# Hand-scheduled five-engine kernel that fuses layernorm, a Mamba-style scan branch and a 32-expert top-8 MoE branch, software-pipelined over 16 sequences with raw semaphores

A Trainium2 kernel in raw Bass, reviewed for correctness before it was run.

## The reference

~~~python
import numpy as np
import jax
import jax.numpy as jnp
def _softmax(x, axis=-1):
    return jax.nn.softmax(x, axis=axis)
def _gelu(x):
    return jax.nn.gelu(x, approximate=True)
def _silu(x):
    return jax.nn.silu(x)
def _sigmoid(x):
    return jax.nn.sigmoid(x)
def _layernorm(x, axis=-1, eps=1e-05):
    m = jnp.mean(x, axis=axis, keepdims=True)
    v = jnp.var(x, axis=axis, keepdims=True)
    return (x - m) / jnp.sqrt(v + eps)
def _scatter_add(tgt, idx, src, axis=0):
    return tgt.at[idx].add(src)
def _segment_sum(src, seg, n):
    return jax.ops.segment_sum(src, seg, n)
kernel_name = 'mk_prb_d1_jaxref_r8_040e68'
def setup_inputs(seed: int=0):
    np.random.seed(seed)
    _w = jnp.asarray
    def _L0_attn_setup():
        import jax, jax.numpy as jnp
        import numpy as np
        from jax import lax
        B, L, H = (2, 128, 256)
        E, N, TR, K = (512, 16, 128, 4)
        key = jax.random.key(seed)
        ks = jax.random.split(key, 10)
        s = lambda d: 1.0 / np.sqrt(d)
        return {'input_states': jax.random.normal(ks[0], (B, L, H), jnp.float32), 'W_in': jax.random.normal(ks[1], (H, 2 * E), jnp.float32) * s(H), 'conv_kernel': jax.random.normal(ks[2], (E, 1, K), jnp.float32) * s(K), 'conv_bias': jax.random.normal(ks[3], (E,), jnp.float32) * 0.01, 'W_x': jax.random.normal(ks[4], (E, TR + 2 * N), jnp.float32) * s(E), 'W_dt': jax.random.normal(ks[5], (TR, E), jnp.float32) * s(TR), 'b_dt': jax.random.normal(ks[6], (E,), jnp.float32) * 0.01, 'W_out': jax.random.normal(ks[7], (E, H), jnp.float32) * s(E), 'A_log': jax.random.uniform(ks[8], (E, N), jnp.float32, 0.0, 2.0), 'D': jax.random.normal(ks[9], (E,), jnp.float32)}
    _L0_attn_in = _L0_attn_setup()
    def _L0_ffn_setup():
        import jax, jax.numpy as jnp
        import numpy as np
        B, S, H, E, K, I = (2, 128, 256, 32, 8, 96)
        key = jax.random.key(seed)
        ks = jax.random.split(key, 5)
        scaled = lambda k, shp, fan: jax.random.normal(k, shp, jnp.float32) * fan ** (-0.5)
        return {'hidden_states': jax.random.normal(ks[0], (B, S, H), jnp.float32), 'router_w': scaled(ks[1], (E, H), H), 'w_gate': scaled(ks[2], (E, H, I), H), 'w_up': scaled(ks[3], (E, H, I), H), 'w_down': scaled(ks[4], (E, I, H), I)}
    _L0_ffn_in = _L0_ffn_setup()
    _d = {'L0_attn_input_states': _L0_attn_in['input_states'], 'L0_attn_W_in': _L0_attn_in['W_in'], 'L0_attn_conv_kernel': _L0_attn_in['conv_kernel'], 'L0_attn_conv_bias': _L0_attn_in['conv_bias'], 'L0_attn_W_x': _L0_attn_in['W_x'], 'L0_attn_W_dt': _L0_attn_in['W_dt'], 'L0_attn_b_dt': _L0_attn_in['b_dt'], 'L0_attn_W_out': _L0_attn_in['W_out'], 'L0_attn_A_log': _L0_attn_in['A_log'], 'L0_attn_D': _L0_attn_in['D'], 'L0_ffn_router_w': _L0_ffn_in['router_w'], 'L0_ffn_w_gate': _L0_ffn_in['w_gate'], 'L0_ffn_w_up': _L0_ffn_in['w_up'], 'L0_ffn_w_down': _L0_ffn_in['w_down']}
    _x0 = _d['L0_attn_input_states']
    _d['L0_attn_input_states'] = jax.random.normal(jax.random.fold_in(jax.random.key(seed), 1), (16, 256, 256), dtype=_x0.dtype)
    del _x0
    return _d
def reference(L0_attn_input_states, L0_attn_W_in, L0_attn_conv_kernel, L0_attn_conv_bias, L0_attn_W_x, L0_attn_W_dt, L0_attn_b_dt, L0_attn_W_out, L0_attn_A_log, L0_attn_D, L0_ffn_router_w, L0_ffn_w_gate, L0_ffn_w_up, L0_ffn_w_down):
    def _L0_attn_ref(input_states, W_in, conv_kernel, conv_bias, W_x, W_dt, b_dt, W_out, A_log, D):
        import jax, jax.numpy as jnp
        import numpy as np
        from jax import lax
        B, L, H = (2, 128, 256)
        E, N, TR, K = (512, 16, 128, 4)
        b, l, _ = input_states.shape
        dtype = input_states.dtype
        proj = jnp.einsum('blh,he->bel', input_states, W_in)
        hidden, gate = jnp.split(proj, 2, axis=1)
        x = lax.conv_general_dilated(hidden, conv_kernel, window_strides=(1,), padding=((K - 1, K - 1),), feature_group_count=E)[..., :l]
        hidden = jax.nn.silu(x + conv_bias[None, :, None])
        hs_ble = hidden.transpose(0, 2, 1)
        ssm_p = jnp.einsum('ble,ed->bld', hs_ble, W_x)
        dt, Bm, Cm = jnp.split(ssm_p, [TR, TR + N], axis=-1)
        dts = jax.nn.softplus(jnp.einsum('blr,re->ble', dt, W_dt) + b_dt)
        A = -jnp.exp(A_log.astype(jnp.float32))
        dA = jnp.exp(dts[..., None] * A[None, None])
        dBu = dts[..., None] * Bm[:, :, None, :] * hs_ble[..., None]
        def step(state, inp):
            a, bu, c = inp
            state = a * state + bu
            y = jnp.einsum('ben,bn->be', state.astype(dtype), c)
            return (state, y)
        init = jnp.zeros((b, E, N), dtype=dtype)
        _, ys = lax.scan(step, init, (dA.transpose(1, 0, 2, 3), dBu.transpose(1, 0, 2, 3), Cm.transpose(1, 0, 2)))
        scan_out = ys.transpose(1, 2, 0)
        y = (scan_out + hidden * D[None, :, None]) * jax.nn.silu(gate)
        return jnp.einsum('bel,eh->blh', y, W_out)
    def _L0_ffn_ref(hidden_states, router_w, w_gate, w_up, w_down):
        import jax, jax.numpy as jnp
        import numpy as np
        B, S, H, E, K, I = (2, 128, 256, 32, 8, 96)
        Bq, Sq, Hd = hidden_states.shape
        x = hidden_states.reshape(-1, Hd)
        logits = x @ router_w.T
        probs = jax.nn.softmax(logits.astype(jnp.float32), axis=-1)
        rw, sel = jax.lax.top_k(probs, K)
        rw = rw / jnp.sum(rw, axis=-1, keepdims=True)
        rw = rw.astype(x.dtype)
        def body(acc, operand):
            e, wg, wu, wd = operand
            w_e = jnp.sum(jnp.where(sel == e, rw, jnp.zeros_like(rw)), axis=-1)
            h = jax.nn.silu(x @ wg) * (x @ wu)
            return (acc + h @ wd * w_e[:, None], None)
        acc0 = jnp.zeros_like(x)
        acc, _ = jax.lax.scan(body, acc0, (jnp.arange(E), w_gate, w_up, w_down))
        return acc.reshape(Bq, Sq, Hd)
    x = L0_attn_input_states
    xn = _layernorm(x, axis=-1)
    x = x + _L0_attn_ref(xn, L0_attn_W_in, L0_attn_conv_kernel, L0_attn_conv_bias, L0_attn_W_x, L0_attn_W_dt, L0_attn_b_dt, L0_attn_W_out, L0_attn_A_log, L0_attn_D) + _L0_ffn_ref(xn, L0_ffn_router_w, L0_ffn_w_gate, L0_ffn_w_up, L0_ffn_w_down)
    return x
_drawn_inputs = setup_inputs
def setup_inputs(seed=0):
    import zlib
    import numpy as np
    out = dict(_drawn_inputs(seed))
    spreads = {}
    factors = {'L0_attn_conv_bias': 8.0, 'L0_attn_b_dt': 22.201}
    for name, (base, spread) in spreads.items():
        noise = np.random.default_rng([zlib.crc32(name.encode()), seed]).standard_normal(out[name].shape)
        drawn = base * np.exp(spread * noise) if base else spread * noise
        out[name] = jnp.asarray(drawn.astype(out[name].dtype))
    for name, factor in factors.items():
        out[name] = (out[name] * factor).astype(out[name].dtype)
    return out
~~~

## The kernel

A first version; none has passed the check yet.

The kernel keeps all weights resident in SBUF and processes one 256-token sequence per block. While block i runs its 16 state scans and 12 expert-tile pairs, the front half of block i+1 (norm, router, convolution, gates, step sizes) is interleaved slot by slot on the same engines. Scan states are produced by Pool, decayed by ACT, scanned by DVE, transposed by PE and accumulated token-major with C. The tail of block i-1 (final transpose, gating, output projection, residual add) is folded into slots 0 to 2 of block i, and monotone semaphore counts provide the ordering.

~~~python
from contextlib import ExitStack
import concourse.bass as bass
from concourse import mybir
F32 = mybir.dt.float32
ALU = mybir.AluOpType
ACT = mybir.ActivationFunctionType
AX_X = mybir.AxisListType.X
P = 128
def build(nc, x_d, w_in_d, conv_k_d, conv_b_d, w_x_d, w_dt_d, b_dt_d, w_out_d, a_log_d, d_d,
          router_d, w_gate_d, w_up_d, w_down_d, out_d):
    BLOCKS, T, H = x_d.shape
    E, NS = a_log_d.shape
    TAPS = conv_k_d.shape[2]
    R = w_dt_d.shape[0]
    X, _, U = w_gate_d.shape
    TT, HT, ET = T // P, H // P, E // P
    UT = X * U // P
    PAIRS = UT // 2
    TOPK = 8
    assert (TT, HT, ET, R, NS) == (2, 2, 4, P, 16) and BLOCKS % 2 == 0 and UT == 24
    PAIR_AT = [s for s in range(NS) if s % 4 != 1]
    assert len(PAIR_AT) == PAIRS
    FRONT = ["xnT", "logits", "hid0", "hid1", "gate0", "gate1", "weightsT", "low", "C", "dt0", "dt1"]
    READER = {"logits": "V", "gate0": "V", "gate1": "V"}
    NA = sum(READER.get(k, "A") == "A" for k in FRONT)
    NV = len(FRONT) - NA
    FRONT_AT = {s + 1: k for s, k in enumerate(FRONT)}
    GROUP = 3
    GROUPS = PAIRS // GROUP
    BCH = 4
    PIECES = []
    for e in range(4):
        for t in range(3):
            lo, hi = max(e * U, t * P), min((e + 1) * U, (t + 1) * P)
            if lo < hi:
                PIECES.append((t, lo - t * P, hi - t * P, e))
    TRI = 2 * GROUP // 3
    with ExitStack() as ctx:
        def sb(name, shape):
            return ctx.enter_context(nc.sbuf_tensor(name, shape, F32))
        def pb(name, shape):
            return ctx.enter_context(nc.psum_tensor(name, shape, F32))
        def sem(name):
            return ctx.enter_context(nc.semaphore(name))
        w_gate = sb("w_gate", [P, HT, UT * P])
        w_up = sb("w_up", [P, HT, UT * P])
        w_down = sb("w_down", [P, UT, H])
        w_in = sb("w_in", [P, HT, 2 * E])
        w_x = sb("w_x", [P, ET, R + 2 * NS])
        w_dt = sb("w_dt", [P, E])
        w_out = sb("w_out", [P, ET, H])
        router = sb("router", [P, HT, X])
        router_rows = sb("router_rows", [X, H])
        ident = sb("ident", [P, P])
        neg_a = sb("neg_a", [P, ET, NS])
        conv_k = sb("conv_k", [P, ET, TAPS])
        conv_b = sb("conv_b", [P, ET])
        b_dt = sb("b_dt", [P, ET])
        d_half = sb("d_half", [P, ET])
        x_in = sb("x_in", [P, TT, H])
        stats = sb("stats", [P, TT, 6])
        moments = sb("moments", [P, TT, 2])
        var_eps = sb("var_eps", [P, TT])
        minus_half = sb("minus_half", [P, TT])
        eps = sb("eps", [P, TT])
        rstd = sb("rstd", [P, TT])
        xn = sb("xn", [P, TT, H])
        xnT = sb("xnT", [P, 2, HT, T])
        lmax = sb("lmax", [P, TT])
        logit = sb("logit", [P, TT, X])
        expl = sb("expl", [P, TT, X])
        top = sb("top", [P, TT, TOPK])
        rest = sb("rest", [P, TT, X])
        topsum = sb("topsum", [P, TT])
        inv = sb("inv", [P, TT])
        rw = sb("rw", [P, TT, X])
        rwT = sb("rwT", [X, T])
        hp = sb("hp", [P, ET, T + TAPS - 1])
        conv = sb("conv", [P, ET, T])
        tmp = sb("tmp", [P, ET, T])
        u2 = sb("u2", [P, 2, ET, T])
        gate2 = sb("gate2", [P, 2, ET, T])
        dt = sb("dt", [P, 2, ET, T])
        du2 = sb("du2", [P, 2, ET, T])
        low = sb("low", [P, T])
        bcT = sb("bcT", [2 * NS, T])
        c_tok = sb("c_tok", [P, 2, TT, 2 * NS])
        b_rep = sb("b_rep", [P, NS, T])
        rw_rep = sb("rw_rep", [P, 2, 2 * GROUP, T])
        decay = sb("decay", [P, 2, ET, T])
        state = sb("state", [P, 2, ET, T])
        acc = sb("acc", [P, TT, E])
        moe = sb("moe", [P, 3, 2, T])
        res = sb("res", [P, TT, H])
        pair_ps = pb("pair_ps", [P, 2, 2, 2, T])
        turn_ps = pb("turn_ps", [P, TT, E])
        out_ps = pb("out_ps", [P, TT, H])
        front_ps = pb("front_ps", [P, 2, T])
        rw_dram = nc.dram_tensor("rw_dram", [2, X, T], F32).ap()
        b_dram = nc.dram_tensor("b_dram", [2, NS, T], F32).ap()
        w_small_loaded = sem("w_small_loaded")
        w_front_loaded = sem("w_front_loaded")
        w_pair_loaded = sem("w_pair_loaded")
        w_late_loaded = sem("w_late_loaded")
        zeroed = sem("zeroed")
        started = sem("started")
        ident_ready = sem("ident_ready")
        router_turned = sem("router_turned")
        router_ready = sem("router_ready")
        a_exp = sem("a_exp")
        a_ready = sem("a_ready")
        x_loaded = sem("x_loaded")
        stats_ready = sem("stats_ready")
        moments_ready = sem("moments_ready")
        var_ready = sem("var_ready")
        rstd_ready = sem("rstd_ready")
        xn_ready = sem("xn_ready")
        front_filled = sem("front_filled")
        front_read_a = sem("front_read_a")
        front_read_v = sem("front_read_v")
        lmax_ready = sem("lmax_ready")
        expl_ready = sem("expl_ready")
        top_ready = sem("top_ready")
        rw_step = sem("rw_step")
        rw_ready = sem("rw_ready")
        rw_stored = sem("rw_stored")
        b_stored = sem("b_stored")
        gate_tanh = sem("gate_tanh")
        gate_ready = sem("gate_ready")
        conv_step = sem("conv_step")
        conv_tanh = sem("conv_tanh")
        u2_ready = sem("u2_ready")
        z_ready = sem("z_ready")
        nabs_ready = sem("nabs_ready")
        soft_step = sem("soft_step")
        dt_ready = sem("dt_ready")
        du_ready = sem("du_ready")
        b_loaded = [sem(f"b_loaded{c}") for c in range(NS // BCH)]
        rw_loaded = [sem(f"rw_loaded{g}") for g in range(2)]
        decay_ready = sem("decay_ready")
        b_ready = sem("b_ready")
        scanned = sem("scanned")
        turned = sem("turned")
        added = sem("added")
        pair_filled = sem("pair_filled")
        pair_tanh = sem("pair_tanh")
        pair_mul = sem("pair_mul")
        pair_ready = sem("pair_ready")
        pair_used = sem("pair_used")
        y_turned = sem("y_turned")
        y_step = sem("y_step")
        y_ready = sem("y_ready")
        out_filled = sem("out_filled")
        res_loaded = sem("res_loaded")
        res_ready = sem("res_ready")
        stored = sem("stored")
        def wait_alone(eng, signal, value):
            if not isinstance(value, int):
                eng.wait_ge(started, 1)
            eng.wait_ge(signal, value)
        def act_reads(k):
            return sum(READER.get(f, "A") == "A" for f in FRONT[:k])
        def blocks(eng, body):
            body(0, 0, True, False)
            with eng.Fori(0, (BLOCKS - 2) // 2) as g:
                body(2 * g + 1, 1, False, False)
                body(2 * g + 2, 0, False, False)
            body(BLOCKS - 1, 1, False, True)
        block = ctx.enter_context(nc.Block())
        @block.sync
        def _(sp):
            def tokens(dram, i):
                return dram[i, :, :] if isinstance(i, int) else dram[bass.ds(i, 1), :, :].rearrange("o t h -> (o t) h")
            def load_x(i):
                sp.dma_start(x_in[:, :, :], tokens(x_d, i).rearrange("(c p) h -> p c h", p=P)).then_inc(x_loaded, 16)
            def load_res(i):
                sp.dma_start(res[:, :, :], tokens(x_d, i).rearrange("(c p) h -> p c h", p=P)).then_inc(res_loaded, 16)
            def load_rw(i, q, group):
                for t, lo, hi, e in PIECES:
                    dst = rw_rep[lo:hi, group % 2, t::3, :]
                    first = group * TRI * 4 + e
                    src = rw_dram[q, first:first + 4 * (TRI - 1) + 1:4, :]
                    sp.dma_start(dst, src[None, :, :].broadcast_to([hi - lo, TRI, T])).then_inc(rw_loaded[group % 2], 16)
            def load_b(q, c):
                src = b_dram[q, c * BCH:(c + 1) * BCH, :]
                sp.dma_start(b_rep[:, c * BCH:(c + 1) * BCH, :], src[None, :, :].broadcast_to([P, BCH, T])).then_inc(b_loaded[c], 16)
            load_x(0)
            sp.dma_start(router_rows[:, :], router_d).then_inc(w_small_loaded, 16)
            sp.dma_start(neg_a[:, :, :], a_log_d.rearrange("(c p) n -> p c n", p=P)).then_inc(w_small_loaded, 16)
            sp.dma_start(conv_k[:, :, :], conv_k_d.rearrange("(c p) o k -> p c (o k)", p=P)).then_inc(w_small_loaded, 16)
            for dst, src in ((conv_b, conv_b_d), (b_dt, b_dt_d), (d_half, d_d)):
                sp.dma_start(dst[:, :], src.rearrange("(c p) -> p c", p=P), allow_slow_non_contiguous=True).then_inc(w_small_loaded, 16)
            sp.dma_start(w_in[:, :, :], w_in_d.rearrange("(k p) e -> p k e", p=P)).then_inc(w_front_loaded, 16)
            sp.dma_start(w_x[:, :, :], w_x_d.rearrange("(k p) e -> p k e", p=P)).then_inc(w_front_loaded, 16)
            sp.dma_start(w_dt[:, :], w_dt_d).then_inc(w_front_loaded, 16)
            for k in range(HT):
                for dst, src in ((w_gate, w_gate_d), (w_up, w_up_d)):
                    sp.dma_start(dst[:, k, :].rearrange("p (e i) -> p e i", e=X),
                                 src[:, k * P:(k + 1) * P, :].rearrange("e p i -> p e i")).then_inc(w_pair_loaded, 16)
            sp.dma_start(w_down[:, :, :], w_down_d.rearrange("e i h -> (e i) h").rearrange("(j p) h -> p j h", p=P)).then_inc(w_late_loaded, 16)
            sp.dma_start(w_out[:, :, :], w_out_d.rearrange("(k p) h -> p k h", p=P)).then_inc(w_late_loaded, 16)
            sp.wait_ge(xn_ready, 1)
            load_x(1)
            sp.wait_ge(rw_stored, 16)
            load_rw(0, 0, 0)
            load_rw(0, 0, 1)
            sp.wait_ge(b_stored, 16)
            for c in range(NS // BCH):
                load_b(0, c)
            def store(i):
                wait_alone(sp, res_ready, i + 1)
                sp.dma_start(tokens(out_d, i).rearrange("(c p) h -> p c h", p=P), res[:, :, :]).then_inc(stored, 16)
            def residual(i, first):
                if not first:
                    wait_alone(sp, stored, i * 16)
                load_res(i)
            def main(i, q, first, last):
                if not first:
                    store(i - 1)
                    residual(i, False)
                else:
                    residual(0, True)
                for group in (2, 3):
                    sp.wait_ge(pair_ready, i * PAIRS + (group - 1) * GROUP)
                    load_rw(i, q, group)
                if last:
                    return
                multiplied = i * PAIRS + 3 * GROUP
                if not isinstance(multiplied, int):
                    multiplied = sp.snap(multiplied)
                wait_alone(sp, rw_stored, (i + 2) * 16)
                sp.wait_ge(pair_ready, multiplied)
                load_rw(i + 1, 1 - q, 0)
                wait_alone(sp, b_stored, (i + 2) * 16)
                for c in range(NS // BCH):
                    sp.wait_ge(b_ready, i * NS + (c + 1) * BCH)
                    load_b(1 - q, c)
                sp.wait_ge(pair_ready, (i + 1) * PAIRS)
                load_rw(i + 1, 1 - q, 1)
            def prefetch(i):
                wait_alone(sp, xn_ready, i + 2)
                load_x(i + 2)
            main(0, 0, True, False)
            prefetch(0)
            with sp.Fori(0, (BLOCKS - 2) // 2 - 1) as g:
                for k in (1, 2):
                    main(2 * g + k, k % 2, False, False)
                    prefetch(2 * g + k)
            main(BLOCKS - 3, 1, False, False)
            prefetch(BLOCKS - 3)
            main(BLOCKS - 2, 0, False, False)
            main(BLOCKS - 1, 1, False, True)
            store(BLOCKS - 1)
            sp.wait_ge(stored, BLOCKS * 16)
            sp.wait_ge(rw_stored, BLOCKS * 16)
            sp.wait_ge(b_stored, BLOCKS * 16)
        @block.gpsimd
        def _(pool):
            pool.memset(minus_half[:, :], -0.5).then_inc(started, 1)
            pool.memset(eps[:, :], 1e-5).then_inc(started, 1)
            pool.memset(ident[:, :], 0.0).then_inc(zeroed, 1)
            pool.memset(hp[:, :, 0:TAPS - 1], 0.0).then_inc(zeroed, 1)
            pool.memset(decay[:, :, :, 0:1], 0.0).then_inc(zeroed, 1)
            pool.wait_ge(zeroed, 1)
            pool.affine_select(out=ident[:, :], in_=ident[:, :], compare_op=ALU.not_equal, fill=1.0, base=0,
                               pattern=[[-1, P]], channel_multiplier=1).then_inc(ident_ready, 1)
            def norm(i):
                pool.wait_ge(started, 2)
                pool.wait_ge(moments_ready, i + 1)
                pool.tensor_tensor(var_eps[:, :], moments[:, :, 1], eps[:, :], ALU.add).then_inc(var_ready, 1)
                pool.wait_ge(var_ready, i + 1)
                pool.tensor_tensor(rstd[:, :], var_eps[:, :], minus_half[:, :], ALU.pow).then_inc(rstd_ready, 1)
            def step_input(i, q):
                pool.wait_ge(dt_ready, i + 1)
                pool.tensor_tensor(du2[:, q, :, :], u2[:, q, :, :], dt[:, q, :, :], ALU.mult).then_inc(du_ready, 1)
            def state_input(i, q, n, m):
                if n == 0:
                    pool.wait_ge(du_ready, i + 1)
                if n % BCH == 0:
                    pool.wait_ge(b_loaded[n // BCH], (i + 1) * 16)
                if not (isinstance(i, int) and i == 0 and n < 2):
                    pool.wait_ge(turned, i * NS + n - 1)
                pool.tensor_tensor(state[:, m, :, :], du2[:, q, :, :],
                                   b_rep[:, n, :][:, None, :].broadcast_to([P, ET, T]), ALU.mult).then_inc(b_ready, 1)
            def weigh(i, p):
                if p % GROUP == 0:
                    group = p // GROUP
                    pool.wait_ge(rw_loaded[group % 2], (i * (GROUPS // 2) + group // 2 + 1) * 16 * len(PIECES))
                pool.wait_ge(pair_mul, i * PAIRS + p + 1)
                k = 2 * (p % GROUP)
                pool.tensor_tensor(moe[:, p % 3, :, :], moe[:, p % 3, :, :],
                                   rw_rep[:, (p // GROUP) % 2, k:k + 2, :], ALU.mult).then_inc(pair_ready, 1)
            norm(0)
            step_input(0, 0)
            state_input(0, 0, 0, 0)
            def main(i, q, first, last):
                for s in range(NS):
                    if s < NS - 1:
                        state_input(i, q, s + 1, (s + 1) % 2)
                    elif not last:
                        state_input(i + 1, 1 - q, 0, 0)
                    if s in PAIR_AT:
                        weigh(i, PAIR_AT.index(s))
                    if not last and s == 0:
                        norm(i + 1)
                    if not last and s == 13:
                        step_input(i + 1, 1 - q)
            blocks(pool, main)
        @block.scalar
        def _(act):
            act.wait_ge(w_small_loaded, 6 * 16)
            act.activation(neg_a[:, :, :], neg_a[:, :, :], ACT.Exp).then_inc(a_exp, 1)
            act.wait_ge(router_turned, 1)
            act.activation(router[:, :, :], front_ps[:, 0, 0:HT * X].rearrange("p (k e) -> p k e", k=HT), ACT.Copy).then_inc(router_ready, 1)
            def decays(i, q, n, m):
                if n == 0:
                    act.wait_ge(dt_ready, i + 1)
                if isinstance(i, int) and i == 0 and n < 2:
                    act.wait_ge(zeroed, 3)
                else:
                    act.wait_ge(scanned, i * NS + n - 1)
                for e in range(ET):
                    last = act.activation(decay[:, m, e, 1:T], dt[:, q, e, 1:T], ACT.Exp, scale=neg_a[:, e, n:n + 1])
                last.then_inc(decay_ready, 1)
            def pair(i, p):
                act.wait_ge(pair_filled, i * PAIRS + p + 1)
                if not (isinstance(i, int) and i == 0 and p < 3):
                    act.wait_ge(pair_used, i * PAIRS + p - 2)
                act.activation(moe[:, p % 3, :, :], pair_ps[:, p % 2, 0, :, :], ACT.Tanh, scale=0.5).then_inc(pair_tanh, 1)
            def front(k, i, q):
                name = FRONT[k]
                act.wait_ge(front_filled, i * len(FRONT) + k + 1)
                if name == "xnT":
                    act.activation(xnT[:, q, :, :], front_ps[:, :, :], ACT.Copy).then_inc(front_read_a, 1)
                elif name in ("hid0", "hid1"):
                    e = 2 * (name == "hid1")
                    if name == "hid0":
                        act.wait_ge(zeroed, 3)
                    if not (isinstance(i, int) and i == 0):
                        act.wait_ge(conv_step, i * 3)
                    act.activation(hp[:, e:e + 2, TAPS - 1:], front_ps[:, :, :], ACT.Copy).then_inc(front_read_a, 1)
                elif name in ("gate0", "gate1"):
                    e = 2 * (name == "gate1")
                    act.activation(gate2[:, q, e:e + 2, :], front_ps[:, :, :], ACT.Tanh, scale=0.5).then_inc(gate_tanh, 1)
                elif name == "weightsT":
                    if not (isinstance(i, int) and i == 0):
                        act.wait_ge(rw_stored, i * 16)
                    act.activation(rwT[:, :], front_ps[0:X, 0, :], ACT.Copy).then_inc(front_read_a, 1)
                    act.wait_ge(front_read_a, i * NA + act_reads(k) + 1)
                    act.dma_start(rw_dram[q, :, :], rwT[:, :]).then_inc(rw_stored, 16)
                elif name == "low":
                    if not (isinstance(i, int) and i == 0):
                        act.wait_ge(b_stored, i * 16)
                    act.activation(bcT[:, :], front_ps[0:2 * NS, 1, :], ACT.Copy, scale=0.5)
                    act.activation(low[:, :], front_ps[:, 0, :], ACT.Copy, scale=0.5).then_inc(front_read_a, 1)
                    act.wait_ge(front_read_a, i * NA + act_reads(k) + 1)
                    act.dma_start(b_dram[q, :, :], bcT[0:NS, :]).then_inc(b_stored, 16)
                elif name == "C":
                    act.activation(c_tok[:, q, :, :], front_ps[:, 0, 0:TT * 2 * NS].rearrange("p (t n) -> p t n", t=TT),
                                   ACT.Copy, scale=0.5).then_inc(front_read_a, 1)
                elif name in ("dt0", "dt1"):
                    e = 2 * (name == "dt1")
                    for j in range(2):
                        last = act.activation(conv[:, e + j, :], front_ps[:, j, :], ACT.Identity, bias=b_dt[:, e + j:e + j + 1])
                    last.then_inc(front_read_a, 1)
            def router_exp(i):
                act.wait_ge(lmax_ready, i * 2 + 2)
                act.activation(expl[:, :, :], logit[:, :, :], ACT.Exp).then_inc(expl_ready, 1)
            def conv_first(i):
                act.wait_ge(front_read_a, i * NA + act_reads(FRONT.index("hid1")) + 1)
                if not (isinstance(i, int) and i == 0):
                    act.wait_ge(dt_ready, i)
                for e in range(ET):
                    last = act.activation(conv[:, e, :], hp[:, e, 0:T], ACT.Identity, bias=conv_b[:, e:e + 1], scale=conv_k[:, e, 0:1])
                last.then_inc(z_ready, 1)
            def conv_silu(i):
                act.wait_ge(conv_step, i * 3 + 3)
                act.activation(tmp[:, :, :], conv[:, :, :], ACT.Tanh, scale=0.5).then_inc(conv_tanh, 1)
            def softplus(i):
                act.wait_ge(nabs_ready, i + 1)
                act.activation(tmp[:, :, :], tmp[:, :, :], ACT.Exp).then_inc(soft_step, 1)
                act.wait_ge(soft_step, 2 * i + 1)
                act.activation(tmp[:, :, :], tmp[:, :, :], ACT.Ln, bias=1.0).then_inc(soft_step, 1)
            def front_at(s, i, q):
                if s in FRONT_AT:
                    front(s - 1, i, q)
                if s == 3:
                    router_exp(i)
                if s == 4:
                    conv_first(i)
                if s == 6:
                    conv_silu(i)
                if s == 12:
                    softplus(i)
            for s in range(NS):
                front_at(s, 0, 0)
            decays(0, 0, 0, 0)
            def main(i, q, first, last):
                for s in range(NS):
                    if s < NS - 1:
                        decays(i, q, s + 1, (s + 1) % 2)
                    elif not last:
                        decays(i + 1, 1 - q, 0, 0)
                    if s in PAIR_AT:
                        pair(i, PAIR_AT.index(s))
                    if not last:
                        front_at(s, i + 1, 1 - q)
            blocks(act, main)
        @block.vector
        def _(dve):
            dve.wait_ge(a_exp, 1)
            dve.tensor_scalar(neg_a[:, :, :], neg_a[:, :, :], -1.0, None, ALU.mult).then_inc(a_ready, 1)
            dve.tensor_scalar(d_half[:, :], d_half[:, :], 0.5, None, ALU.mult).then_inc(a_ready, 1)
            def norm(i):
                dve.wait_ge(x_loaded, (i + 1) * 16)
                for c in range(TT):
                    last = dve.bn_stats(stats[:, c, :], x_in[:, c, :])
                last.then_inc(stats_ready, 1)
                wait_alone(dve, stats_ready, i + 1)
                for c in range(TT):
                    last = dve.bn_aggr(moments[:, c, :], stats[:, c, :])
                last.then_inc(moments_ready, 1)
            def normed(i):
                dve.wait_ge(rstd_ready, i + 1)
                if not (isinstance(i, int) and i == 0):
                    dve.wait_ge(front_filled, (i - 1) * len(FRONT) + 1)
                for c in range(TT):
                    last = dve.tensor_scalar(xn[:, c, :], x_in[:, c, :], moments[:, c, 0:1], rstd[:, c:c + 1],
                                             ALU.subtract, ALU.mult)
                last.then_inc(xn_ready, 1)
            def logits(i):
                ps = front_ps[:, 0, 0:TT * X].rearrange("p (t e) -> p t e", t=TT)
                dve.wait_ge(front_filled, i * len(FRONT) + FRONT.index("logits") + 1)
                dve.tensor_reduce(lmax[:, :], ps, AX_X, ALU.max).then_inc(lmax_ready, 1)
                dve.wait_ge(lmax_ready, 2 * i + 1)
                dve.tensor_tensor(logit[:, :, :], ps, lmax[:, :, None].broadcast_to([P, TT, X]), ALU.subtract).then_inc(lmax_ready, 1)
            def route(i):
                wait_alone(dve, expl_ready, i + 1)
                for c in range(TT):
                    last = dve.max(top[:, c, :], expl[:, c, :])
                last.then_inc(top_ready, 1)
                wait_alone(dve, top_ready, i + 1)
                for c in range(TT):
                    dve.match_replace(rest[:, c, :], top[:, c, :], expl[:, c, :], -1.0)
                dve.tensor_reduce(topsum[:, :], top[:, :, :], AX_X, ALU.add).then_inc(rw_step, 1)
                dve.wait_ge(rw_step, 3 * i + 1)
                dve.reciprocal(inv[:, :], topsum[:, :]).then_inc(rw_step, 1)
                dve.scalar_tensor_tensor(out=rest[:, :, :], in0=rest[:, :, :], scalar=0.0, in1=expl[:, :, :],
                                         op0=ALU.is_lt, op1=ALU.mult).then_inc(rw_step, 1)
                dve.wait_ge(rw_step, 3 * i + 3)
                if not (isinstance(i, int) and i == 0):
                    dve.wait_ge(front_filled, (i - 1) * len(FRONT) + FRONT.index("weightsT") + 1)
                dve.scalar_tensor_tensor(out=rw[:, :, :], in0=rest[:, :, :], scalar=0.5,
                                         in1=inv[:, :, None].broadcast_to([P, TT, X]), op0=ALU.mult, op1=ALU.mult).then_inc(rw_ready, 1)
            def gate(i, q, k):
                name = FRONT[k]
                e = 2 * (name == "gate1")
                dve.wait_ge(gate_tanh, 2 * i + e // 2 + 1)
                dve.scalar_tensor_tensor(out=gate2[:, q, e:e + 2, :], in0=gate2[:, q, e:e + 2, :], scalar=1.0,
                                         in1=front_ps[:, :, :], op0=ALU.add, op1=ALU.mult).then_inc(front_read_v, 1)
            def taps(i):
                dve.wait_ge(z_ready, i + 1)
                for k in range(1, TAPS):
                    if k > 1:
                        dve.wait_ge(conv_step, 3 * i + k - 1)
                    for e in range(ET):
                        last = dve.scalar_tensor_tensor(out=conv[:, e, :], in0=hp[:, e, k:k + T], scalar=conv_k[:, e, k:k + 1],
                                                        in1=conv[:, e, :], op0=ALU.mult, op1=ALU.add)
                    last.then_inc(conv_step, 1)
            def silu(i, q):
                dve.wait_ge(conv_tanh, i + 1)
                dve.scalar_tensor_tensor(out=u2[:, q, :, :], in0=tmp[:, :, :], scalar=1.0, in1=conv[:, :, :],
                                         op0=ALU.add, op1=ALU.mult).then_inc(u2_ready, 1)
            def minus_abs(i):
                dve.wait_ge(front_read_a, (i + 1) * NA)
                dve.scalar_tensor_tensor(out=tmp[:, :, :], in0=conv[:, :, :], scalar=-1.0, in1=conv[:, :, :],
                                         op0=ALU.mult, op1=ALU.min).then_inc(nabs_ready, 1)
            def steps(i, q):
                dve.wait_ge(soft_step, 2 * i + 2)
                dve.scalar_tensor_tensor(out=dt[:, q, :, :], in0=conv[:, :, :], scalar=0.0, in1=tmp[:, :, :],
                                         op0=ALU.max, op1=ALU.add).then_inc(dt_ready, 1)
            def scan(i, n, m):
                dve.wait_ge(decay_ready, i * NS + n + 1)
                dve.wait_ge(b_ready, i * NS + n + 1)
                h = state[:, m, :, :].rearrange("p e t -> p (e t)")
                dve.tensor_tensor_scan(h, decay[:, m, :, :].rearrange("p e t -> p (e t)"), h, 0.0,
                                       ALU.mult, ALU.add).then_inc(scanned, 1)
            def add_state(i, q, n):
                for c in range(TT):
                    dve.wait_ge(turned, i * NS + n + 1)
                    scale = c_tok[:, q, c, NS + n:NS + n + 1]
                    if n == 0:
                        if not (isinstance(i, int) and i == 0):
                            dve.wait_ge(y_turned, i)
                        last = dve.tensor_scalar(acc[:, c, :], turn_ps[:, c, :], scale, None, ALU.mult)
                    else:
                        dve.wait_ge(added, i * NS + n)
                        last = dve.scalar_tensor_tensor(out=acc[:, c, :], in0=turn_ps[:, c, :], scalar=scale,
                                                        in1=acc[:, c, :], op0=ALU.mult, op1=ALU.add)
                last.then_inc(added, 1)
            def pair(i, p):
                dve.wait_ge(pair_tanh, i * PAIRS + p + 1)
                m = moe[:, p % 3, :, :]
                dve.scalar_tensor_tensor(out=m, in0=m, scalar=1.0, in1=pair_ps[:, p % 2, 0, :, :],
                                         op0=ALU.add, op1=ALU.mult).then_inc(y_step, 1)
                dve.wait_ge(y_step, i * PAIRS + p + 1)
                dve.tensor_tensor(m, m, pair_ps[:, p % 2, 1, :, :], ALU.mult).then_inc(pair_mul, 1)
            def gated(i, q):
                dve.wait_ge(y_turned, i + 1)
                for e in range(ET):
                    last = dve.scalar_tensor_tensor(out=u2[:, q, e, :], in0=u2[:, q, e, :], scalar=d_half[:, e:e + 1],
                                                    in1=turn_ps[:, e // 2, (e % 2) * T:(e % 2 + 1) * T], op0=ALU.mult, op1=ALU.add)
                last.then_inc(y_ready, 1)
                dve.wait_ge(y_ready, 2 * i + 1)
                dve.scalar_tensor_tensor(out=u2[:, q, :, :], in0=u2[:, q, :, :], scalar=0.5, in1=gate2[:, q, :, :],
                                         op0=ALU.mult, op1=ALU.mult).then_inc(y_ready, 1)
            def total(i):
                dve.wait_ge(out_filled, i + 1)
                dve.wait_ge(res_loaded, (i + 1) * 16)
                dve.tensor_tensor(res[:, :, :], res[:, :, :], out_ps[:, :, :], ALU.add).then_inc(res_ready, 1)
            def front_at(s, i, q):
                if s == 0:
                    norm(i)
                    normed(i)
                if s == 2:
                    logits(i)
                if s == 3:
                    route(i)
                if s == 5:
                    taps(i)
                    gate(i, q, s - 1)
                if s == 6:
                    gate(i, q, s - 1)
                    silu(i, q)
                if s == 11:
                    minus_abs(i)
                if s == 12:
                    steps(i, q)
            for s in range(NS):
                front_at(s, 0, 0)
            def main(i, q, first, last):
                for s in range(NS):
                    scan(i, s, s % 2)
                    if s > 0:
                        add_state(i, q, s - 1)
                    elif not first:
                        add_state(i - 1, 1 - q, NS - 1)
                    if s == 1 and not first:
                        gated(i - 1, 1 - q)
                    if s in PAIR_AT:
                        pair(i, PAIR_AT.index(s))
                    if s == 2 and not first:
                        total(i - 1)
                    if not last:
                        front_at(s, i + 1, 1 - q)
            blocks(dve, main)
            end = BLOCKS - 1
            add_state(end, 1, NS - 1)
            gated(end, 1)
            total(end)
        @block.tensor
        def _(pe):
            pe.wait_ge(ident_ready, 1)
            pe.wait_ge(w_small_loaded, 6 * 16)
            for k in range(HT):
                last = pe.transpose(front_ps[:, 0, k * X:(k + 1) * X], router_rows[:, k * P:(k + 1) * P], ident[0:X, 0:X])
            last.then_inc(router_turned, 1)
            def front(k, i, q):
                name = FRONT[k]
                before = FRONT[k - 1]
                if not (isinstance(i, int) and i == 0 and k == 0):
                    if k == 0:
                        pe.wait_ge(front_read_a, i * NA)
                    elif before == "logits":
                        pe.wait_ge(lmax_ready, 2 * i + 2)
                    elif before in ("gate0", "gate1"):
                        pe.wait_ge(front_read_v, 2 * i + FRONT[:k].count("gate0") + FRONT[:k].count("gate1"))
                    else:
                        pe.wait_ge(front_read_a, i * NA + act_reads(k))
                else:
                    pe.wait_ge(router_ready, 1)
                if name == "xnT":
                    pe.wait_ge(xn_ready, i + 1)
                    for h in range(HT):
                        for c in range(TT):
                            last = pe.transpose(front_ps[:, h, c * P:(c + 1) * P], xn[:, c, h * P:(h + 1) * P], ident[:, :])
                elif name == "logits":
                    for c in range(TT):
                        for h in range(HT):
                            last = pe.matmul(front_ps[:, 0, c * X:(c + 1) * X], xnT[:, q, h, c * P:(c + 1) * P], router[:, h, :],
                                             start=(h == 0), stop=(h == HT - 1))
                elif name in ("hid0", "hid1", "gate0", "gate1"):
                    if isinstance(i, int) and i == 0:
                        pe.wait_ge(w_front_loaded, 3 * 16)
                    for j in range(2):
                        m = 2 * (k - FRONT.index("hid0")) + j
                        for h in range(HT):
                            last = pe.matmul(front_ps[:, j, :], w_in[:, h, m * P:(m + 1) * P], xnT[:, q, h, :],
                                             start=(h == 0), stop=(h == HT - 1))
                elif name == "weightsT":
                    pe.wait_ge(rw_ready, i + 1)
                    for c in range(TT):
                        last = pe.transpose(front_ps[0:X, 0, c * P:(c + 1) * P], rw[:, c, :], ident[:, :])
                elif name == "low":
                    pe.wait_ge(u2_ready, i + 1)
                    for e in range(ET):
                        last = pe.matmul(front_ps[:, 0, :], w_x[:, e, 0:R], u2[:, q, e, :], start=(e == 0), stop=(e == ET - 1))
                    for e in range(ET):
                        last = pe.matmul(front_ps[0:2 * NS, 1, :], w_x[:, e, R:R + 2 * NS], u2[:, q, e, :],
                                         start=(e == 0), stop=(e == ET - 1))
                elif name == "C":
                    for c in range(TT):
                        last = pe.matmul(front_ps[:, 0, c * 2 * NS:(c + 1) * 2 * NS], bcT[:, c * P:(c + 1) * P],
                                         ident[0:2 * NS, 0:2 * NS], start=True, stop=True)
                elif name in ("dt0", "dt1"):
                    for j in range(2):
                        m = 2 * (name == "dt1") + j
                        last = pe.matmul(front_ps[:, j, :], w_dt[:, m * P:(m + 1) * P], low[:, :], start=True, stop=True)
                last.then_inc(front_filled, 1)
            def turn(i, n, m):
                pe.wait_ge(scanned, i * NS + n + 1)
                if n > 0:
                    pe.wait_ge(added, i * NS + n)
                elif not (isinstance(i, int) and i == 0):
                    pe.wait_ge(y_ready, 2 * i)
                for c in range(TT):
                    for e in range(ET):
                        last = pe.transpose(turn_ps[:, c, e * P:(e + 1) * P], state[:, m, e, c * P:(c + 1) * P], ident[:, :])
                last.then_inc(turned, 1)
            def turn_y(i):
                pe.wait_ge(added, (i + 1) * NS)
                for e in range(ET):
                    for c in range(TT):
                        at = (e % 2) * T + c * P
                        last = pe.transpose(turn_ps[:, e // 2, at:at + P], acc[:, c, e * P:(e + 1) * P], ident[:, :])
                last.then_inc(y_turned, 1)
            def pair_in(i, q, p):
                if isinstance(i, int) and i == 0 and p == 0:
                    pe.wait_ge(w_pair_loaded, 4 * 16)
                if not (isinstance(i, int) and i == 0 and p < 2):
                    pe.wait_ge(pair_mul, i * PAIRS + p - 1)
                for which, w in ((0, w_gate), (1, w_up)):
                    for j in range(2):
                        t = 2 * p + j
                        for h in range(HT):
                            last = pe.matmul(pair_ps[:, p % 2, which, j, :], w[:, h, t * P:(t + 1) * P], xnT[:, q, h, :],
                                             start=(h == 0), stop=(h == HT - 1))
                last.then_inc(pair_filled, 1)
            def pair_out(i, p):
                if isinstance(i, int) and i == 0 and p == 0:
                    pe.wait_ge(w_late_loaded, 2 * 16)
                pe.wait_ge(pair_ready, i * PAIRS + p + 1)
                if p == 0 and not (isinstance(i, int) and i == 0):
                    pe.wait_ge(res_ready, i)
                for j in range(2):
                    for c in range(TT):
                        last = pe.matmul(out_ps[:, c, :], moe[:, p % 3, j, c * P:(c + 1) * P], w_down[:, 2 * p + j, :],
                                         start=(p == 0 and j == 0 and c == 0), stop=False, skip_group_check=True)
                last.then_inc(pair_used, 1)
            def project_y(i, q):
                pe.wait_ge(y_ready, 2 * i + 2)
                for e in range(ET):
                    for c in range(TT):
                        last = pe.matmul(out_ps[:, c, :], u2[:, q, e, c * P:(c + 1) * P], w_out[:, e, :],
                                         start=False, stop=(e == ET - 1), skip_group_check=True)
                last.then_inc(out_filled, 1)
            for k in range(len(FRONT)):
                front(k, 0, 0)
            def main(i, q, first, last):
                for s in range(NS):
                    if s == 1 and not first:
                        turn_y(i - 1)
                    if s in PAIR_AT:
                        p = PAIR_AT.index(s)
                        pair_in(i, q, p)
                        if p >= 2:
                            pair_out(i, p - 2)
                        elif not first:
                            pair_out(i - 1, PAIRS - 2 + p)
                    if s == 2 and not first:
                        project_y(i - 1, 1 - q)
                    if s > 0:
                        turn(i, s - 1, (s - 1) % 2)
                    elif not first:
                        turn(i - 1, NS - 1, 1)
                    if not last and s in FRONT_AT:
                        front(s - 1, i + 1, 1 - q)
            blocks(pe, main)
            end = BLOCKS - 1
            turn(end, NS - 1, 1)
            pair_out(end, PAIRS - 2)
            pair_out(end, PAIRS - 1)
            turn_y(end)
            project_y(end, 1)
_INS = ['L0_attn_input_states', 'L0_attn_W_in', 'L0_attn_conv_kernel', 'L0_attn_conv_bias', 'L0_attn_W_x',
        'L0_attn_W_dt', 'L0_attn_b_dt', 'L0_attn_W_out', 'L0_attn_A_log', 'L0_attn_D', 'L0_ffn_router_w',
        'L0_ffn_w_gate', 'L0_ffn_w_up', 'L0_ffn_w_down']
def kernel(**inputs):
    import numpy as _np
    import concourse.bacc as _bacc
    from concourse import mybir as _mybir
    from concourse.bass_utils import run_bass_kernel_spmd as _run
    nc = _bacc.Bacc("TRN2", target_bir_lowering=False, num_devices=1)
    arrays, args = {}, []
    for name in _INS:
        a = _np.ascontiguousarray(inputs[name])
        arrays[f"in_{name}_dram"] = a
        args.append(nc.dram_tensor(f"in_{name}_dram", a.shape, _mybir.dt.from_np(a.dtype), kind="ExternalInput").ap())
    shape = inputs['L0_attn_input_states'].shape
    args.append(nc.dram_tensor("out_0_dram", shape, _mybir.dt.float32, kind="ExternalOutput").ap())
    build(nc, *args)
    r = _run(nc, [arrays], core_ids=[0])
    return r.results[0]["out_0_dram"]
~~~

## The check

The check is the build for the chip, then a run in the instruction-level simulator with its race detector on. The run must end, and the outputs must be finite and agree with the reference within bounds. The ways it can end:

A. it passes
B. a data race: two accesses to the same memory (SBUF, PSUM or DRAM) that nothing orders, a PSUM bank conflict among them
C. a semaphore race: a wait that different increments can meet, or an increment or clear that is not ordered with a wait and can change what the wait sees
D. deadlock or hang: instructions wait on each other for ever, whether the build finds the cycle, the simulator stops, or the run times out
E. NaN or inf turns up in an output or on the way
F. wrong values: finite, but they differ from the reference by more than the check allows
G. a read of memory that was never written or still holds another tile's data, or an access out of bounds
H. the build refuses the kernel: no space, an operand or instruction that the hardware rules do not allow, or a check of the builder such as low-precision accumulation
I. the chip stops the program with an error

## The review, before the run

**Capacity.** The SBUF tensors total about 208,200 bytes per partition. The Trainium skill's SBUF page leaves about 208 KiB (212,992 bytes), so they fit narrowly. PSUM takes 4+2+1+1 = 8 banks exactly. There are 60 semaphores.

**Front bank (`front_ps`).** Each `front(k)` on PE waits for the reader of step k-1. The `act_reads` counts come out right (xnT 1, hid0 2, hid1 3, weightsT 4, low 5, C 6, dt0 7, dt1 8 = `NA`). The logits step is guarded by `lmax_ready` 2i+2 and the gates by `front_read_v`. Safe.

**Pairs.** `pair_ps[p%2]` is refilled after `pair_mul` i*12+p-1, and `moe[p%3]` after `pair_used` i*12+p-2. Both equal the last reader's count. Safe.

**Routing weights.** There are six pieces, so a group adds 96 to `rw_loaded`. Waits of (2i+group//2+1)*96 match, and each buffer is reloaded only after `pair_ready` covers its last use. `b_rep` chunks have their own semaphores and wait for `b_ready`. The `rw_dram` and `b_dram` halves are rewritten two blocks later, after their loads were consumed. Safe.

**Scan buffers.** `state[m]` waits for `turned` i*16+n-1 and `decay[m]` for `scanned` i*16+n-1, both meaning step n-2. Decay column 0 stays zero, which resets the flattened scan at each channel tile. ACT never waits for `a_ready`, but `dt_ready` comes from a later DVE instruction, so `neg_a` is ordered.

**Numerics.** `u2` and `gate2` carry a factor 2. The 0.5 scales on `low`, `bcT`, `c_tok`, `d_half` and the final gating cancel it. Softplus and the left-padded convolution match the reference. In `out_ps` only the first matmul has `start`, so the other half of the bank overwrites on cleared bits, as the Trainium skill's PSUM page describes.

**Least trusted: `turn_ps` at the block boundary.** It holds the state transposes and also the result of `turn_y`, which `gated` reads. The two engines' orders in slot 1 of any block after the first are:

- PE: `turn_y(i - 1)`, then `turn(i, 0, 0)`. With n = 0 the latter executes `pe.wait_ge(y_ready, 2 * i)`, so that `gated(i-1)` has finished reading the bank.
- DVE: `scan(i, 1, 1)`, then `add_state(i, q, 0)`, and only then `if s == 1 and not first: gated(i - 1, 1 - q)`.

With i = 1:

- `turned` reaches 15 in block 0 and 16 from `turn(0, 15, 1)` in slot 0 of block 1.
- `add_state(1, q, 0)` waits for `turned` >= 17, which only `turn(1, 0, 0)` can supply.
- `turn(1, 0, 0)` waits for `y_ready` >= 2. Only `gated` increments `y_ready`, and `gated(0)` brings it to 2.
- `gated(0)` sits behind `add_state(1, q, 0)` in the same in-order DVE stream.

PE waits for DVE and DVE waits for PE. No other increment of either semaphore exists, and DVE has no path around its wait.

The other engines stop behind them. Pool's `state_input(1, q, 2, 0)` needs `turned` 17. SP's `store(0)` needs `res_ready` 1 from `total(0)` in DVE slot 2. ACT stops at `decays(1, q, 4, 0)`, which needs `scanned` 19.

Block 0 escapes because `not first` skips `gated` and the integer test skips the `y_ready` wait. The PE wait itself is necessary, since dropping it would overwrite the bank under `gated`. The repair is on DVE: issue `gated(i - 1, 1 - q)` before `add_state(i, q, 0)` in slot 1.

**What could come earlier.** A build refusal is possible: Pool `ALU.pow` in `tensor_tensor`, the tight SBUF, or register-valued waits. No unordered access was found in the prologue or block 0. Same-engine reads after writes on DVE and ACT all pass through a semaphore.

Chances: A 2%, B 3%, C 2%, D 86%, E 1%, F 1%, G 1%, H 3%, I 1%.

Forecast: D.

## The result

The version deadlocked.

~~~text
DeadlockException: Deadlock detected!
simulate(): machine quiescent with 23 timeline(s) still parked — deadlock:
  core 0 I-1131: parked on SemWait { wait: SyncWait { sync_type: semaphore, id: 117, ant_name: Some("front_filled"), wait_mode: sem_ge_reg, wait_value: None, wait_reg: Some("Activation_tmp_1128") }, receive_overhead_ns: 8 }
  core 0 I-1133: parked on DeviceAcquire { device: Engine { engine: Activation, component: WAIT_STAGE }, role: OTHER, parts: DeviceParts { mask: 65535, mode: 0 } }
  core 0 I-2110: parked on SemWait { wait: SyncWait { sync_type: semaphore, id: 146, ant_name: Some("turned"), wait_mode: sem_ge_reg, wait_value: None, wait_reg: Some("DVE_tmp_2060") }, receive_overhead_ns: 11 }
  core 0 I-3475: parked on DeviceAcquire { device: Engine { engine: PE, component: WAIT_STAGE }, role: OTHER, parts: DeviceParts { mask: 65535, mode: 0 } }
  core 0 I-3475: parked on SemWait { wait: SyncWait { sync_type: semaphore, id: 155, ant_name: Some("y_ready"), wait_mode: sem_ge_reg, wait_value: None, wait_reg: Some("PE_tmp_3472") }, receive_overhead_ns: 29 }
  core 0 I-3476: parked on DeviceAcquire { device: Engine { engine: PE, component: WAIT_STAGE }, role: OTHER, parts: DeviceParts { mask: 65535, mode: 0 } }
  core 0 I-3477: parked on DeviceAcquire { device: Engine { engine: PE, component: WAIT_STAGE }, role: OTHER, parts: DeviceParts { mask: 65535, mode: 0 } }
  core 0 I-3478: parked on DeviceAcquire { device: Engine { engine: PE, component: WAIT_STAGE }, role: OTHER, parts: DeviceParts { mask: 65535, mode: 0 } }
  core 0 I-3479: parked on DeviceAcquire { device: Engine { engine: PE, component: WAIT_STAGE }, role: OTHER, parts: DeviceParts { mask: 65535, mode: 0 } }
  core 0 I-3480: parked on DeviceAcquire { device: Engine { engine: PE, component: WAIT_STAGE }, role: OTHER, parts: DeviceParts { mask: 65535, mode: 0 } }
  core 0 I-3481: parked on DeviceAcquire { device: Engine { engine: PE, component: WAIT_STAGE }, role: OTHER, parts: DeviceParts { mask: 65535, mode: 0 } }
  core 0 I-3482: parked on DeviceAcquire { device: Engine { engine: PE, component: WAIT_STAGE }, role: OTHER, parts: DeviceParts { mask: 65535, mode: 0 } }
  core 0 I-4814: parked on SemWait { wait: SyncWait { sync_type: semaphore, id: 158, ant_name: Some("res_ready"), wait_mode: sem_ge_reg, wait_value: None, wait_reg: Some("SP_tmp_137") }, receive_overhead_ns: 0 }
  core 0 I-545: parked on SemWait { wait: SyncWait { sync_type: semaphore, id: 146, ant_name: Some("turned"), wait_mode: sem_ge_reg, wait_value: None, wait_reg: Some("Pool_tmp_542") }, receive_overhead_ns: 35 }
[cut]
~~~

## The repair

A later version passed the same check. Against the failing version:

~~~diff
--- before.py
+++ after.py
@@ -214,7 +214,11 @@
                 if not first:
                     wait_alone(sp, stored, i * 16)
                 load_res(i)
-            def main(i, q, first, last):
+            def main(i, q, first, last, ahead):
+                if ahead:
+                    sp.wait_ge(x_loaded, (i + 2) * 16)
+                    sp.wait_ge(xn_ready, i + 2)
+                    load_x(i + 2)
                 if not first:
                     store(i - 1)
                     residual(i, False)
@@ -225,11 +229,8 @@
                     load_rw(i, q, group)
                 if last:
                     return
-                multiplied = i * PAIRS + 3 * GROUP
-                if not isinstance(multiplied, int):
-                    multiplied = sp.snap(multiplied)
                 wait_alone(sp, rw_stored, (i + 2) * 16)
-                sp.wait_ge(pair_ready, multiplied)
+                sp.wait_ge(pair_ready, i * PAIRS + 3 * GROUP)
                 load_rw(i + 1, 1 - q, 0)
                 wait_alone(sp, b_stored, (i + 2) * 16)
                 for c in range(NS // BCH):
@@ -237,19 +238,13 @@
                     load_b(1 - q, c)
                 sp.wait_ge(pair_ready, (i + 1) * PAIRS)
                 load_rw(i + 1, 1 - q, 1)
-            def prefetch(i):
-                wait_alone(sp, xn_ready, i + 2)
-                load_x(i + 2)
-            main(0, 0, True, False)
-            prefetch(0)
+            main(0, 0, True, False, True)
             with sp.Fori(0, (BLOCKS - 2) // 2 - 1) as g:
-                for k in (1, 2):
-                    main(2 * g + k, k % 2, False, False)
-                    prefetch(2 * g + k)
-            main(BLOCKS - 3, 1, False, False)
-            prefetch(BLOCKS - 3)
-            main(BLOCKS - 2, 0, False, False)
-            main(BLOCKS - 1, 1, False, True)
+                main(2 * g + 1, 1, False, False, True)
+                main(2 * g + 2, 0, False, False, True)
+            main(BLOCKS - 3, 1, False, False, True)
+            main(BLOCKS - 2, 0, False, False, False)
+            main(BLOCKS - 1, 1, False, True, False)
             store(BLOCKS - 1)
             sp.wait_ge(stored, BLOCKS * 16)
             sp.wait_ge(rw_stored, BLOCKS * 16)
@@ -541,12 +536,12 @@
             def main(i, q, first, last):
                 for s in range(NS):
                     scan(i, s, s % 2)
+                    if s == 1 and not first:
+                        gated(i - 1, 1 - q)
                     if s > 0:
                         add_state(i, q, s - 1)
                     elif not first:
                         add_state(i - 1, 1 - q, NS - 1)
-                    if s == 1 and not first:
-                        gated(i - 1, 1 - q)
                     if s in PAIR_AT:
                         pair(i, PAIR_AT.index(s))
                     if s == 2 and not first:
~~~

## Which parts matter

Each of these was run through the same check:

- only the part of the repair at lines 228 to 232 (from `multiplied = i * PAIRS + 3 * GROUP`) of the failing version: deadlocked, as before
- only the part of the repair at lines 544 to 544 (from `if s > 0:`) of the failing version: failed with a data race ("RaceCondition: Single-core race (core 0) / READ(u2) without proper synchronization with prior op WRITE(u2) which is DVE instruction #158, but this READ is only synchronized with DVE instructions through #155. / Prior Instruction I-2127 : DVE TensorScalarPtr wait:S[y_turned]>=R[DVE_tmp_2056] out=[dt.float32@u2_set:[[2048, 128], [1, 256]]] in=[dt.float32@u2_set:[[2048, 128], [1, 256]], dt.float32@d_half_set:[[4, 128], [1, 1]], dt.float32@turn_ps_set:[[1024, 128], [1, 256]]] op0=AluOpType.mult reverse0=False op1=AluOpType.add reverse1=False apply_transpose=")
- only the part of the repair at lines 548 to 549 (from `if s == 1 and not first:`) of the failing version: deadlocked, as before
- the repair without its part at lines 228 to 232 (from `multiplied = i * PAIRS + 3 * GROUP`) of the failing version: passed the check
- the repair without its part at lines 544 to 544 (from `if s > 0:`) of the failing version: deadlocked, as before
- the repair without its part at lines 548 to 549 (from `if s == 1 and not first:`) of the failing version: failed with a data race ("RaceCondition: Single-core race (core 0) / READ(u2) without proper synchronization with prior op WRITE(u2) which is DVE instruction #158, but this READ is only synchronized with DVE instructions through #155. / Prior Instruction I-2129 : DVE TensorScalarPtr wait:S[y_turned]>=R[DVE_tmp_2058] out=[dt.float32@u2_set:[[2048, 128], [1, 256]]] in=[dt.float32@u2_set:[[2048, 128], [1, 256]], dt.float32@d_half_set:[[4, 128], [1, 1]], dt.float32@turn_ps_set:[[1024, 128], [1, 256]]] op0=AluOpType.mult reverse0=False op1=AluOpType.add reverse1=False apply_transpose=")

## Why

**The fault.** The cycle lies between DVE and PE in slot 1 of a block that has a predecessor.

On DVE, `main` runs `scan(i, s, s % 2)`, then `add_state(i, q, s - 1)`, and only then `if s == 1 and not first:` with `gated(i - 1, 1 - q)`. On PE, slot 1 runs `turn_y(i - 1)` and then `turn(i, s - 1, (s - 1) % 2)`. That `turn` has n = 0, so it executes `pe.wait_ge(y_ready, 2 * i)`.

**Counting it out.** Block 0 is emitted with i as a plain integer and `first` true, so it skips both `gated` and the `y_ready` wait. Block 1 is `body(2 * g + 1, 1, False, False)` with g = 0.

- Slot 0: PE's `turn(0, 15, 1)` brings `turned` to 16. DVE's `add_state(0, 1 - q, 15)` brings `added` to 16.
- Slot 1, PE: `turn_y(0)` needs `added` 16, passes, and raises `y_turned` to 1. Then `turn(1, 0, 0)` parks on `y_ready` >= 2.
- Slot 1, DVE: `scan(1, 1, 1)` passes. Then `add_state(1, q, 0)` parks on `turned` >= 17.

Only `turn(1, 0, 0)` can raise `turned` to 17. Only `gated` increments `y_ready`, and `gated(0)` stands behind the parked `add_state`. Each engine therefore waits for an instruction that lies behind the other's wait.

**Matching the message.** The tool prints no wait values, but each semaphore name fits this trip.

- DVE is on `turned` and PE on `y_ready`, with further PE instructions queued in its wait stage.
- Pool is on `turned`: slot 1 opens with `state_input(1, q, 2, 0)`, which needs 17.
- SP is on `res_ready`: `store(0)` needs `total(0)`, which is in DVE slot 2.
- ACT is on `front_filled`: in slot 1 its `front(0, 2, ...)` needs 23, and PE issues that fill after the parked `turn`.

**The repair.** It moves `gated(i - 1, 1 - q)` ahead of `add_state` (line 544) and deletes the later call (lines 548 to 549). From other engines `gated(0)` waits only for `y_turned` 1, which `turn_y(0)` supplies before PE's wait. It raises `y_ready` to 2, `turn(1, 0, 0)` runs, `turned` reaches 17, and `add_state(1, q, 0)` follows. The PE wait, which protects `turn_ps` while `gated` reads it, is kept. This cures the cycle and does not hide it.

Both halves of the move are needed.

- Deleting alone, or the repair without the insertion, leaves no `gated` in the blocks, so `y_ready` never reaches 2. Both runs deadlocked.
- Inserting alone, or the repair without the deletion, runs `gated` twice, and both runs raced on `u2`. The numbers fit: if the first call ends at DVE #155 and `add_state` takes #156 and #157, the second call starts at #158. A reader waiting for `y_ready` >= 2, as `project_y` does, is ordered only through #155. The printed message does not name the reader, so that last step is inferred.

The `multiplied` / `snap` lines have nothing to do with the fault: alone they deadlocked, and the repair without them passed.

**Not settled.** The SP changes that replace `prefetch` with `ahead` were never isolated. They cannot break the cycle, because the increments that the two parked waits lack are those of PE and DVE in the cycle itself. By the code the old `prefetch` also completes in time, so the two-line move should suffice, but the move alone was not run.

## On a chip

The kernel would hang on a chip too, since two in-order instruction streams each wait for a semaphore count that only a later instruction of the other supplies. This rests on the code and on the Trainium skill's "Debugging Trainium Hangs", which lists an unsatisfiable set of semaphore waits as a cause of kernel hangs and `NRT_TIMEOUT` as one form of the failed execute.

## The review in hindsight

The review named the fault, the two engines, the counts 17 and 2, and the move of `gated` that the passing version makes. The deciding step was to write PE's and DVE's slot 1 side by side in code order, at the first block where `not first` holds, and to ask for each wait which single instruction could satisfy it. Treating `turn_ps` as one PSUM tensor with two uses, state transposes and the final turned y, led to that place.

The account of ACT was wrong: "ACT stops at `decays(1, q, 4, 0)`, which needs `scanned` 19." The tool shows ACT on `front_filled`. ACT's slot 1 ends with `front_at(s, i + 1, 1 - q)`, and `FRONT_AT` maps slot 1 to step 0. ACT therefore waits for `front_filled` 23, which PE issues only after its parked `turn(1, 0, 0)`. The `decays` in slot 3 is never reached. The review followed ACT's decay waits and skipped its front steps. The verdict does not depend on this.

## What to carry to other kernels

When a software-pipelined kernel puts the tail of one block inside the next, list each engine's instructions for the first block that has a predecessor, and for every wait find the one increment that satisfies it and what stands before that increment in its own stream. A first block with its waits skipped proves nothing about the following ones. A PSUM tensor reused for two purposes needs its last reader issued before that same engine waits for the refill. When the cure is a reordering, move the call and do not copy it: here the duplicate call put semaphore counts ahead of the data and became a race on `u2`.
